# A change to a kernel

A Trainium2 kernel in raw Bass. Each change is traced through the code before it is run; then its result is given, and at the end why.

## The inputs

From the reference program:

~~~python
kernel_name = 'mk_seq_preln_d1_jaxref_r4_f01435'
_drawn_inputs = setup_inputs
def setup_inputs(seed: int=0):
    np.random.seed(seed)
    _w = jnp.asarray
    def _L0_attn_setup():
        import jax, jax.numpy as jnp
        import numpy as np
        BLOCK_H = 32
        BLOCK_W = 32
        N_FEAT = 1024
        K_FEAT = 1024
        key = jax.random.key(seed)
        k1, k2, k3 = jax.random.split(key, 3)
        data = jax.random.normal(k1, (4, 256, K_FEAT), dtype=jnp.float32)
        weight = jax.random.normal(k2, (N_FEAT, K_FEAT), dtype=jnp.float32) * 0.02
        nb, kb = (N_FEAT // BLOCK_H, K_FEAT // BLOCK_W)
        block_pattern = jax.random.randint(k3, (nb, kb), 0, 2, dtype=jnp.int32)
        mask = jnp.repeat(jnp.repeat(block_pattern, BLOCK_H, axis=0), BLOCK_W, axis=1)
        return {'data': data, 'weight': weight, 'mask': mask}
    _L0_attn_in = _L0_attn_setup()
    def _L0_ffn_setup():
        import jax, jax.numpy as jnp
        import numpy as np
        TOP_K = 2
        key = jax.random.key(seed)
        k0, k1, k2 = jax.random.split(key, 3)
        B, S, D, H, E = (4, 512, 1024, 1024, 8)
        sc = 1.0 / np.sqrt(D).astype(np.float32)
        x = jax.random.normal(k0, (B, S, D), dtype=jnp.float32)
        W_gate = jax.random.normal(k1, (D, E), dtype=jnp.float32) * sc
        b_gate = jnp.zeros((E,), dtype=jnp.float32)
        W_e = jax.random.normal(k2, (E, D, H), dtype=jnp.float32) * sc
        b_e = jnp.zeros((E, H), dtype=jnp.float32)
        return {'x': x, 'W_gate': W_gate, 'b_gate': b_gate, 'W_e': W_e, 'b_e': b_e}
    _L0_ffn_in = _L0_ffn_setup()
    _d = {'L0_attn_data': _L0_attn_in['data'], 'L0_attn_weight': _L0_attn_in['weight'], 'L0_attn_mask': _L0_attn_in['mask'], 'L0_ffn_W_gate': _L0_ffn_in['W_gate'], 'L0_ffn_b_gate': _L0_ffn_in['b_gate'], 'L0_ffn_W_e': _L0_ffn_in['W_e'], 'L0_ffn_b_e': _L0_ffn_in['b_e']}
    _x0 = _d['L0_attn_data']
    _d['L0_attn_data'] = jax.random.normal(jax.random.fold_in(jax.random.key(seed), 1), (4, 512, 1024), dtype=_x0.dtype)
    del _x0
    return _d
def setup_inputs(seed=0):
    import zlib
    import numpy as np
    out = dict(_drawn_inputs(seed))
    spreads = {'L0_ffn_b_gate': (0.0, 0.1), 'L0_ffn_b_e': (0.0, 0.1)}
    factors = {}
    for name, (base, spread) in spreads.items():
        noise = np.random.default_rng([zlib.crc32(name.encode()), seed]).standard_normal(out[name].shape)
        drawn = base * np.exp(spread * noise) if base else spread * noise
        out[name] = jnp.asarray(drawn.astype(out[name].dtype))
    for name, factor in factors.items():
        out[name] = (out[name] * factor).astype(out[name].dtype)
    return out
~~~

## The kernel

This version passes the check below. Parts that the changes do not touch are left out, as marked.

~~~python
from contextlib import ExitStack
import concourse.bass as bass
from concourse import mybir
F32 = mybir.dt.float32
F32R = mybir.dt.float32r
F16 = mybir.dt.float16
BF16 = mybir.dt.bfloat16
I32 = mybir.dt.int32
U16 = mybir.dt.uint16
ALU = mybir.AluOpType
ACT = mybir.ActivationFunctionType
AX = mybir.AxisListType
P = 128
EPS = 1e-5
TOP_K = 2
HI, LO = 0, 1
PASSES = [(HI, HI), (HI, LO), (LO, HI)]
# ... lines 18 to 21 left out
def build(nc, data, weight, w_gate, b_gate, w_e, b_e, data_t, weight_t, mask_blocks, out):
    N_TOK, D = data.shape
    N_EXP, _, H = w_e.shape
    KT = D // P
    NB = N_TOK // P
    HALF = 512
    NH = H // HALF
    NT = D // P
    SUB = 32
    NSUB = D // SUB
    JB = N_TOK // P
# ... lines 33 to 37 left out
    FIRST = 4
# ... lines 39 to 41 left out
    SURE = N_BLOCKS - 3
    FEW = 16
    assert (SNAP + 1) * P * TOP_K >= EARLY * P * N_EXP and SNAP < NB - 3
    assert TAIL < SURE and N_EXP % 2 == 0 and JB == 2 * N_EXP
    assert D == 1024 and H == D and weight.shape == (D, D) and NC == P and N_EXP == 8
# ... lines 47 to 52 stand in the diff
        x2_planes = nc.dram_tensor("x2_planes", (N_TOK, 2 * D), U16, kind="Internal").ap()
        cursor = [(nc.sbuf_base + 63) // 64 * 64]
        def at(name, shape, dt, offset):
            return nc.alloc_sbuf_tensor_at(name, shape, dt, offset=offset)
        def sb(name, shape, dt):
# ... lines 58 to 61 left out
            t = at(name, shape, dt, cursor[0])
            cursor[0] += (size + 31) // 32 * 32
            return t
        slot_base = cursor[0]
        slots = sb("slots", [P, 2, 2, KT, H], F32R)
        slot_bytes = 2 * KT * H * 4
        w_stage = at("w_stage", [P, NT, D], F32, slot_base)
# ... lines 69 to 75 stand in the diff
        bias_offset = cursor[0]
        planes = [at("planes_even", [P, 2, D], U16, raw_offset), at("planes_odd", [P, 2, D], U16, bias_offset + H * 4)]
        bias_slot = sb("bias_slot", [P, 2, H], F32)
        xb = sb("xb", [P, 2, D], F32)
        xr_offset = cursor[0]
        xr = sb("xr", [P, 2, D], F32)
        x3 = [at("x3_0", [P, 3, KT, P], BF16, slot_base + 6 * KT * H), at("x3_1", [P, 3, KT, P], BF16, slot_base + 6 * KT * H + 6 * D),
              at("x3_2", [P, 3, KT, P], BF16, cursor[0])]
        xT = sb("xT", [P, 2, 2, KT, P], F32R)
        x2 = sb("x2", [P, 2, D], F32)
# ... lines 86 to 89 left out
        ones16 = sb("ones16", [P, P], F16)
# ... lines 91 to 102 left out
        fold = diagonal[:, 0:2 * N_EXP]
# ... lines 104 to 107 left out
        row_hot = sb("row_hot", [P, N_EXP, P], F16)
        gates = sb("gates", [P, KT, 32], F32)
        gated = sb("gated", [P, P], F32)
# ... lines 111 to 114 left out
        end, cursor[0] = cursor[0], rows_b_offset
# ... lines 116 to 127 left out
        cursor[0] = end
        kept = sb("kept", [P, NB], F32)
# ... lines 130 to 184 left out
        end, cursor[0] = cursor[0], xr_offset
# ... lines 186 to 215 left out
        through = sb("through", [P, N_EXP], I32)
# ... lines 217 to 224 left out
        assert cursor[0] <= xr_offset + D * 4 and end <= nc.sbuf_usable_end
        turned = [at("turned_even", [P, 2 * KT, P], U16, routing_offset), at("turned_odd", [P, 2 * KT, P], U16, xr_offset + D * 4)]
        def flat(block):
            return block.rearrange("p k t -> p (k t)")
        def rows_of(b, cols=slice(0, D)):
            return (rows_a[:, cols], rows_b[:, cols], x2[:, 0, cols], x2[:, 1, cols])[ring_of(b)]
        def resid(t, cols=slice(0, D)):
            if t < FIRST:
                return w_stage[:, 2 + t, cols]
            return (xr[:, 0, cols], x2T[:].rearrange("p k t -> p (k t)")[:, cols], xr[:, 1, cols])[t % 3]
        def uses_of(ring, t):
            return len([u for u in range(FIRST, t) if u % 3 == ring])
        def raw_t(t):
            place = {2: 0, 3: 1, 4: 6, 5: 7}.get(t)
            return xb[:, t % 2, :] if place is None else w_stage[:, place, :]
        spread = row_hot[:].rearrange("p e r -> p (e r)").rearrange("p (r q) -> p r q", q=P)
        sum_row = raw[:, 1, :]
        diagonals = bias_slot[:, 1, :].rearrange("p (r n) -> p r n", n=P)
        def tok_col(b):
            return tok_early[:, b:b + 1] if b < EARLY else tok_of[:, b - EARLY:b - EARLY + 1]
# ... lines 245 to 252 stand in the diff
        psU = psG[:, 256:512]
        def psB(c):
            at_col = 256 + NSUB * (c // 2)
# ... lines 256 to 262 stand in the diff
        psV = psG[:, 72:72 + N_EXP]
# ... lines 264 to 270 stand in the diff
            return ctx.enter_context(nc.semaphore(name))
        def even_odd(name):
            return [sem(name + "_even"), sem(name + "_odd")]
        s_first, s_const, s_vconst = sem("s_first"), sem("s_const"), sem("s_vconst")
        s_wg, s_bg = sem("s_wg"), sem("s_bg")
        s_spare = sem("s_spare")
        s_w = [sem(f"s_w{r}") for r in range(NT)]
        s_m = [sem(f"s_m{r}") for r in range(NT)]
        l_x, l_raw, l_bias = (even_odd(n) for n in ("l_x", "l_raw", "l_bias"))
        l_x0 = [sem(f"l_x0_{t}") for t in range(FIRST + 2)]
        l_xr0 = [sem(f"l_xr0_{t}") for t in range(FIRST)]
        l_x1f = sem("l_x1f")
        s_r = [sem(f"s_r{r}") for r in range(NT)]
        l_xr, l_x1 = ([sem(f"{n}_{i}") for i in range(3)] for n in ("l_xr", "l_x1"))
        l_w0 = [sem(f"l_w0_{kt}") for kt in range(KT)]
        l_x2, l_add = (even_odd(n) for n in ("l_x2", "l_add"))
        l_gather = [sem(f"l_gather{i}") for i in range(3)]
        l_planes_in = even_odd("l_planes_in")
        c_sum, c_blocks, c_blocks_n, c_wlo = sem("c_sum"), sem("c_blocks"), sem("c_blocks_n"), sem("c_wlo")
        c_spread, c_spread_n, c_repeat = sem("c_spread"), sem("c_spread_n"), sem("c_repeat")
        c_masked, c_whi, c_rows = sem("c_masked"), sem("c_whi"), sem("c_rows")
        c_diag, c_sums, c_srow = sem("c_diag"), sem("c_sums"), sem("c_srow")
        c_cor, c_sown, c_shift = sem("c_cor"), sem("c_sown"), sem("c_shift")
        c_top4, c_place = sem("c_top4"), sem("c_place")
        c_mean1, c_sq1, c_t1, c_xhi, c_xlo = sem("c_mean1"), sem("c_sq1"), sem("c_t1"), sem("c_xhi"), sem("c_xlo")
        c_mm, c_res, c_st2, c_ln2 = sem("c_mm"), sem("c_res"), sem("c_st2"), sem("c_ln2")
        c_rs1, c_rs2 = sem("c_rs1"), sem("c_rs2")
# ... lines 298 to 303 stand in the diff
        c_turn, c_rhi, c_rlo, c_half = sem("c_turn"), sem("c_rhi"), sem("c_rlo"), sem("c_half")
        c_out, c_seed, c_bits = sem("c_out"), sem("c_seed"), sem("c_bits")
        c_first, c_pick = sem("c_first"), sem("c_pick")
        c_pace = sem("c_pace")
        l_tail = [sem(f"l_tail{i}") for i in range(N_BLOCKS - SURE)]
        c_w3, c_x3 = sem("c_w3"), sem("c_x3")
        c_order, c_expert, c_cols = sem("c_order"), sem("c_expert"), sem("c_cols")
        c_planes, c_clear = sem("c_planes"), sem("c_clear")
        l_turn = even_odd("l_turn")
        l_planes = even_odd("l_planes")
        c_tok_half = sem("c_tok_half")
        ST, TOP, PLACE, HOT, RS1, RS2, GATES = 3, 11, 4, 3, 2, 4, 5
# ... lines 316 to 353 left out
        def group_of(t):
            return t - FIRST + 1
        def x_side(t):
            return psT[:, 0, :, :] if t == NB else raw_t(t).rearrange("p (k t) -> p k t", t=P)
# ... lines 358 to 364 left out
        def _(eng):
            def load_x(t):
                if t in (2, 3, 4, 5):
                    eng.wait_ge(c_wlo, {2: 1, 3: 2, 4: 7, 5: 8}[t])
                elif t in (6, 7):
                    eng.wait_ge(c_xlo, t - 5)
# ... lines 371 to 377 stand in the diff
                if t < FIRST:
                    eng.wait_ge(c_wlo, 3 + t)
                elif t >= FIRST + 3:
# ... lines 381 to 383 left out
                eng.dma_start(resid(t), data[t * P:(t + 1) * P, :]).then_inc(landed, 16)
            def load_mask(c):
                eng.dma_start(mask_stage[:, c, :], mask_blocks[c * P:(c + 1) * P, :]).then_inc(s_m[c], 16)
            def load_wt(c):
                eng.dma_start(w_stage[:, c, :], weight_t[c * P:(c + 1) * P, :]).then_inc(s_w[c], 16)
# ... lines 389 to 391 left out
            def store_x1(t):
                if t < FIRST:
                    eng.wait_ge(c_cor, NH * (t + 1))
                else:
                    eng.wait_ge(c_res, NH * (t + 1))
                eng.dma_start(out[t * P:(t + 1) * P, :], resid(t)).then_inc(l_x1f if t < FIRST else l_x1[t % 3], 16)
# ... lines 398 to 492 left out
        def _(eng):
            def one_pass(i, psum, p, moving, seeded=False):
                a, b = PASSES[i]
                for kt in range(KT):
                    last = eng.matmul(psum, xT[:, p, a, kt, :], moving(b, kt), start=(i == 0 and kt == 0 and not seeded),
                                      stop=(i == len(PASSES) - 1 and kt == KT - 1), skip_group_check=seeded)
                return last
            def products(psum, p, moving, seeded=False):
                for i in range(len(PASSES)):
                    last = one_pass(i, psum, p, moving, seeded)
                return last
            def w_half(n):
                return lambda part, kt: wT[:, part, kt, n * HALF:(n + 1) * HALF]
# ... lines 506 to 512 left out
            def spread_n():
# ... lines 514 to 516 left out
                for r in range(NT):
                    last = eng.matmul(psD[:, r * NSUB:(r + 1) * NSUB], spread[:, r, :], blocks_n[:].rearrange("p c g -> p (c g)"),
                                      start=True, stop=True)
                last.then_inc(c_spread_n, 1)
            def chunk(i, c, t):
                part_x, part_w = PASSES[i]
                for n in range(NH):
                    mm = eng.matmul(acc(t, n), xT[:, t, part_x, c, :], wT[:, part_w, c, n * HALF:(n + 1) * HALF],
                                    start=(i == 0 and c == 0), stop=(i == 1 and c == KT - 1))
                    if i == 1 and c == KT - 1:
                        mm.then_inc(c_mm, 1)
            def chunk_hh(c, t):
                eng.wait_ge(c_whi, c + 1)
                eng.wait_ge(c_xhi, t + 1)
                chunk(0, c, t)
            def chunk_lh(c, t):
                eng.wait_ge(c_xlo, t + 1)
                chunk(2, c, t)
# ... lines 535 to 540 stand in the diff
                if n == 0 and i == 2:
                    eng.wait_ge(c_xlo, t + 1)
                if i == 0 and t == FIRST - 1:
# ... lines 544 to 550 stand in the diff
                for i in range(len(PASSES)):
                    project_pass(t, n, i)
            def enqueue(t):
# ... lines 554 to 556 left out
                for e in range(N_EXP):
                    last = eng.matmul(psQ[:, e * JB:(e + 1) * JB], row_hot[:, e, :], blk_tok[:, e, :],
                                      start=(t == 0 and e == 0), stop=(t == NB - 1), skip_group_check=True)
                last.then_inc(c_ids, 1)
            def warm(n):
                for _ in range(n):
                    eng.matmul(psT[:, 1, 0, :], ones16[:], tri[:], start=True, stop=True)
            def fold_w(r):
# ... lines 565 to 567 left out
                for q in range(N_QUART):
                    last = eng.matmul(psF[32 * q:32 * q + N_EXP, :], wg[:, r, :], row_stage[:, r, q * QUARTER:(q + 1) * QUARTER],
                                      start=(r == 0), stop=(r == NT - 1))
                if r == NT - 1:
                    last.then_inc(c_fold, 1)
            def row_of_sums(n):
                eng.wait_ge(c_diag, PAIR * (n + 1))
                eng.wait_ge(c_res, NH + n + 1)
                eng.matmul(psT[:, 0, PAIR * n:PAIR * (n + 1), :].rearrange("p r n -> p (r n)"), ones[:],
                           diagonals[:, PAIR * n:PAIR * (n + 1), :].rearrange("p r n -> p (r n)"),
                           start=True, stop=True).then_inc(c_sums, 1)
            def gate(t):
                if t == 0:
                    eng.wait_ge(c_gw, GATES)
                else:
                    eng.wait_ge(c_gated, t)
                for kt in range(KT):
                    q = kt % N_QUART
                    last = eng.matmul(psG[32 * q:32 * q + 32, 0:P], gates[:, kt, :], raw_t(t)[:, kt * P:(kt + 1) * P],
                                      start=(kt < N_QUART), stop=(kt >= KT - N_QUART))
                last.then_inc(c_gate, 1)
            def logits(t):
# ... lines 590 to 600 stand in the diff
            warm(WARM[1])
            chunk_hh(0, 0)
# ... lines 603 to 657 left out
            def positions_first():
# ... lines 659 to 664 left out
                for s in range(FIRST):
                    last = eng.matmul(psN4[:, 1, 0:N_EXP], ones16[:], chosen4[:, s, :], start=(s == 0), stop=(s == FIRST - 1),
                                      skip_group_check=True)
                last.then_inc(c_pos, 1)
            def positions(t):
                g = group_of(t)
                eng.wait_ge(c_top, TOP * (g - 1) + 10)
                eng.wait_ge(c_place, PLACE * (g - 1) + 2)
                eng.matmul(psN[:, 0, :], tri[:], chosen[:], start=True, stop=True)
                eng.matmul(psN[:, 1, :], ones16[:], chosen[:], start=True, stop=True).then_inc(c_pos, 1)
# ... lines 675 to 694 left out
            for c in range(QUARTER // P):
                last = eng.transpose(psU[:, c * P:(c + 1) * P], foldedT[:, c * P:(c + 1) * P], ident[:])
            last.then_inc(c_unfold, 1)
            project_pass(3, 1, 0)
            eng.wait_ge(c_part, 2)
            eng.matmul(psW, ones[:], wg_part[:], start=True, stop=True)
            eng.matmul(psV, ones[:], fold_part[:], start=True, stop=True).then_inc(c_unfold, 1)
            project_pass(3, 1, 1)
            gate(0)
            project_pass(3, 1, 2)
            logits(0)
            gate(1)
            project_pass(4, 0, 0)
            logits(1)
            gate(2)
            project_pass(4, 0, 1)
# ... lines 711 to 751 stand in the diff
            project_pass(7, 1, 2)
            def transpose_rows(b):
# ... lines 754 to 756 left out
                elif b == 1:
                    eng.wait_ge(c_xlo, NB + 1)
                elif b == 2:
# ... lines 760 to 762 left out
                for kt in range(KT):
                    place = psT[:, turn_bank(b), kt, :]
                    rows = rows_of(b, slice(kt * P, (kt + 1) * P))
                    last = eng.matmul(place, rows, ident[:], start=kt % (KT // 2) == 0, stop=True, is_transpose=True,
                                      skip_group_check=True)
# ... lines 768 to 782 stand in the diff
                    project_half(i, 1)
            def early_half(b, n, passes):
                moving = lambda part, kt: slots[:, 0, part, kt, n * HALF:(n + 1) * HALF]
                for i in passes:
                    last = one_pass(i, psO[:, n, :], b % 2, moving, True)
                return last
# ... lines 789 to 801 left out
            eng.matmul(psG[:, 16:17], ahead[:], act_c16[:, 0:1], start=True, stop=True).then_inc(c_tab_p, 1)
# ... lines 803 to 808 left out
            eng.matmul(psG[:, 64:64 + N_LATE], queueT[:], pick[:], start=True, stop=True).then_inc(c_tab_p, 1)
            early_half(1, 0, (1,))
            eng.wait_ge(c_tab_d, 9)
            eng.matmul(psM, ones16[:], meta_in[:], start=True, stop=True).then_inc(c_tab_p, 1)
# ... lines 813 to 819 left out
            for b in range(EARLY, SURE):
# ... lines 821 to 826 left out
                for n in range(NH):
                    cols = slice(n * HALF, (n + 1) * HALF)
                    eng.wait_ge(c_seed, NH * b + n + 1)
                    moving = lambda part, kt: slots[:, bass.ds(s, 1), part, kt, cols].rearrange("p a n -> p (a n)")
                    for i in range(len(PASSES)):
                        if n == 0 and i == len(PASSES) - 1:
                            eng.wait_ge(c_rlo, b)
                        last = one_pass(i, psO[:, n, :], b % 2, moving, True)
# ... lines 835 to 837 left out
            def column_pass(i, n, b):
                piece_x, piece_w = TERMS[i]
                width = eng.shape_register(0)
                for kt in range(KT):
                    last = eng.matmul(result(b, n).shape_from_register(width), x3[b - SURE][:, piece_x, kt, :],
# ... lines 843 to 848 left out
            for b in range(SURE, N_BLOCKS):
                eng.move_shape([eng.shape_register(0)], [[(1, columns[b - SURE])]])
                for n in range(NH):
                    eng.wait_ge(c_seed, NH * b + n + 1)
                    for i in range(len(TERMS)):
                        if n == 0 and i in X3_READY:
                            eng.wait_ge(c_x3, X3 * (b - SURE) + X3_READY[i])
                        last = column_pass(i, n, b)
                    last.then_inc(c_half, 1)
        @block.scalar
        def _(eng):
            def x_hi(t):
                if t == NB:
                    eng.wait_ge(c_t1, 1)
                elif t < FIRST + 2:
# ... lines 864 to 866 left out
                if t >= 2:
                    eng.wait_ge(c_mm, NH * (t - 1))
                eng.activation(xT[:, t % 2, HI, :, :], x_side(t), ACT.Copy).then_inc(c_xhi, 1)
            def block_sums(c):
# ... lines 871 to 873 left out
                eng.activation(rows_a[:], mask_stage[:, c, :], ACT.Copy, accum_out=block_sum[:, c:c + 1]).then_inc(c_sum, 1)
                eng.wait_ge(c_sum, c + 1)
                if c == 0:
                    eng.wait_ge(c_prep, 1)
# ... lines 878 to 884 stand in the diff
                else:
                    eng.wait_ge(l_xr[t % 3], 16 * ((t - FIRST) // 3 + 1))
# ... lines 887 to 892 left out
                eng.activation(junk(t), resid(t), ACT.Copy, scale=-1.0 / D, accum_out=minus_mean1[:, t:t + 1]).then_inc(c_mean1, 1)
            def junk(t):
                return rows_a[:] if t < FIRST else psT[:, 0, :, :].rearrange("p k t -> p (k t)")
            def square1(t):
                eng.wait_ge(c_mean1, t + 1)
                eng.activation(junk(t), resid(t), ACT.Square, bias=minus_mean1[:, t:t + 1],
# ... lines 899 to 902 left out
            def sum_diagonal(r):
                eng.wait_ge(c_rows, r + 1)
                eng.activation(diagonals[:, r, :], ident[:], ACT.Copy, scale=row_sum[:, r:r + 1]).then_inc(c_diag, 1)
            def copy_sums():
                eng.wait_ge(c_sums, NH)
                eng.activation(sum_row, psT[:, 0, :, :].rearrange("p k t -> p (k t)"), ACT.Copy).then_inc(c_srow, 1)
            def fold_out():
                eng.wait_ge(c_fold, 1)
                eng.activation(foldedT[:], psF, ACT.Copy).then_inc(c_fold_out, 1)
            def seed_mean(t, n):
                if n == 0:
# ... lines 914 to 921 stand in the diff
                    eng.wait_ge(c_logit, t)
                eng.activation(gated[:], psG[:, 0:P], ACT.Copy).then_inc(c_gated, 1)
            def split_planes(t):
                eng.wait_ge(c_ln2, t + 1)
                if t == 0:
                    eng.wait_ge(s_spare, 16)
                elif t == 1:
# ... lines 929 to 931 left out
                eng.activation(planes[t % 2][:], x2[:, t % 2, :].bitcast(U16).rearrange("p (d h) -> p h d", h=2), ACT.Copy).then_inc(c_planes, 1)
            def norm2(t):
# ... lines 934 to 937 left out
                eng.activation(x2[:, t % 2, :], resid(t), ACT.Identity,
                               bias=shift2[:, t:t + 1], scale=inverse2[:, t:t + 1]).then_inc(c_ln2, 1)
            eng.wait_ge(c_prep, 1)
            eng.activation(spread.rearrange("p r (g s) -> p (r g) s", s=SUB),
                           diagonal[:].unsqueeze(2).to_broadcast([P, NSUB, SUB]), ACT.Copy).then_inc(c_repeat, 1)
# ... lines 943 to 982 left out
            square1(4)
            mean1(5)
# ... lines 985 to 1011 stand in the diff
            seed_mean(6, 1)
# ... lines 1013 to 1025 stand in the diff
            split_planes(6)
            def seed_half(b, slot, n):
                cols = slice(n * HALF, (n + 1) * HALF)
                if b > 0:
                    eng.wait_ge(c_out, NH * (b - 1) + n + 1)
                else:
                    eng.wait_ge(c_res, NH * (NB - 1) + n + 1)
                if b < EARLY:
                    bias = bias_slot[:, 0, cols]
                else:
                    bias = bias_slot[:, bass.ds(slot, 1), cols].rearrange("p a n -> p (a n)")
                eng.activation(psO[:, n, :], bias, ACT.Copy).then_inc(c_seed, 1)
            for i in range(LOOP, NB + 1):
                if i + 1 < NB:
                    x_hi(i + 1)
                if i < NB:
                    seed_mean(i, 1)
# ... lines 1043 to 1050 left out
                    split_planes(i - 1)
                if i < NB:
                    for kt in HI0_AT.get(i, ()):
# ... lines 1054 to 1064 stand in the diff
                if i < NB:
                    split_planes(i - 1)
            def turn_rows(b):
                eng.wait_ge(l_planes_in[b % 2], 16 * plane_rows_of(b))
                k = turns_of_dma(b)
                if k == 1:
                    eng.wait_ge(l_x1[2], 16 * uses_of(2, NB))
# ... lines 1072 to 1079 stand in the diff
                    eng.wait_ge(c_rhi, 2 * block_turned(k - 2))
                eng.dma_start_transpose(turned_by(b), rows_of(b).bitcast(U16)).then_inc(l_turn[k % 2], 16)
            def join_rows(b):
# ... lines 1083 to 1086 left out
                elif b == LAST:
                    eng.wait_ge(c_x3, X3_TAKEN)
                joined = eng.activation(joined_rows(b).bitcast(U16).rearrange("p (x h) -> p h x", h=2),
                                        turned_by(b).rearrange("p (h k) t -> p h (k t)", h=2), ACT.Copy)
# ... lines 1091 to 1096 left out
                eng.activation(xT[:, b % 2, HI, :, :], x2T[:], ACT.Copy).then_inc(c_rhi, 1)
            def rows_hi(b):
# ... lines 1099 to 1101 left out
                else:
                    eng.wait_ge(c_mm, NH * NB)
                eng.activation(xT[:, b % 2, HI, :, :], psT[:, turn_bank(b), :, :], ACT.Copy).then_inc(c_rhi, 1)
# ... lines 1105 to 1108 left out
                eng.activation(x2T[:], psT[:, turn_bank(b), :, :], ACT.Copy).then_inc(c_rhi, 1)
# ... lines 1110 to 1163 left out
        def _(eng):
# ... lines 1165 to 1169 left out
            eng.memset(gates[:, :, 2 * N_EXP:], 0.0).then_inc(c_gw, 1)
# ... lines 1171 to 1177 left out
            def stats2_half(t, n):
                if t < FIRST:
                    eng.wait_ge(c_cor, NH * t + n + 1)
                else:
                    eng.wait_ge(c_res, NH * t + n + 1)
                if n == 0 and t > 0:
                    eng.wait_ge(c_st2, ST * t)
                eng.bn_stats(st[:, n, :], resid(t, slice(n * HD, (n + 1) * HD))).then_inc(c_st2, 1)
# ... lines 1186 to 1190 left out
            def x_lo(t):
                eng.wait_ge(c_xhi, t + 1)
                eng.tensor_tensor(xT[:, t % 2, LO, :, :], x_side(t), xT[:, t % 2, HI, :, :].bitcast(F32),
                                  ALU.subtract).then_inc(c_xlo, 1)
            def residual(t, n):
                cols = slice(n * HALF, (n + 1) * HALF)
# ... lines 1197 to 1204 stand in the diff
                    eng.wait_ge(c_srow, 1)
                    eng.wait_ge(c_shift, t + 1)
                eng.wait_ge(c_res, NH * t + n + 1)
                eng.scalar_tensor_tensor(resid(t, cols), sum_row[:, cols], shift1[:, t:t + 1], resid(t, cols),
                                         ALU.mult, ALU.add).then_inc(c_cor, 1)
# ... lines 1210 to 1222 stand in the diff
                eng.wait_ge(c_rs2, RS2 * t + 3)
                eng.scalar_tensor_tensor(logit[:], share[:], inverse2[:, t:t + 1], bg[:], ALU.mult, ALU.add).then_inc(c_top, 1)
                eng.wait_ge(c_top, base + 4)
                mine = logit[:].unsqueeze(2).to_broadcast([P, N_EXP, N_EXP])
                other = logit[:].unsqueeze(1).to_broadcast([P, N_EXP, N_EXP])
                eng.tensor_tensor(eq[:], other, mine, ALU.is_equal).then_inc(c_top, 1)
                eng.tensor_tensor(gt[:], other, mine, ALU.is_gt).then_inc(c_top, 1)
                eng.wait_ge(c_top, base + 5)
                eng.tensor_tensor(eq[:], eq[:], tri_e[:], ALU.mult).then_inc(c_top, 1)
                eng.wait_ge(c_top, base + 7)
                eng.tensor_tensor(gt[:], gt[:], eq[:], ALU.add).then_inc(c_top, 1)
                eng.wait_ge(c_top, base + 8)
                eng.tensor_reduce(rank[:], gt[:], AX.X, ALU.add).then_inc(c_top, 1)
                eng.wait_ge(c_top, base + 9)
                eng.wait_ge(c_pos, g)
                if t >= FIRST + 2:
                    eng.wait_ge(c_hot, HOT * (t - 1))
                eng.tensor_tensor(chosen[:], rank[:], two[:], ALU.is_lt).then_inc(c_top, 1)
                eng.wait_ge(c_top, base + 10)
                eng.tensor_tensor(chosen_tok[:, t % 2, :], chosen[:], tok_of_block[:, t:t + 1].to_broadcast([P, N_EXP]), ALU.mult).then_inc(c_top, 1)
            def hots(t, pos_r, pos_j, toks):
# ... lines 1244 to 1248 left out
                eng.tensor_tensor(row_hot[:], lane[:].unsqueeze(1).to_broadcast([P, N_EXP, P]),
# ... lines 1250 to 1252 left out
            def take_places(t):
                g = group_of(t)
                base = PLACE * g
                eng.wait_ge(c_pos, g + 1)
                eng.wait_ge(c_place, base)
# ... lines 1258 to 1260 left out
                eng.wait_ge(c_place, base + 1)
# ... lines 1262 to 1403 left out
            def split_chunk(e, kt):
# ... lines 1405 to 1407 left out
                eng.tensor_copy(slots[:, e % 2, HI, kt, :], raw[:, kt % 2, :]).then_inc(c_split, 1)
                eng.wait_ge(c_split, c + 1)
                eng.tensor_tensor(slots[:, e % 2, LO, kt, :], raw[:, kt % 2, :],
                                  slots[:, e % 2, HI, kt, :].bitcast(F32), ALU.subtract).then_inc(c_split, 1)
            FAR = 3.0e38
            def mask_w(c):
                eng.wait_ge(c_spread, c + 1)
                eng.wait_ge(s_w[c], 16)
                rows = w_stage[:, c, :].rearrange("p (g s) -> p g s", s=SUB)
                eng.scalar_tensor_tensor(rows, psB(c).unsqueeze(2).to_broadcast([P, NSUB, SUB]), 0.0, rows,
# ... lines 1418 to 1423 left out
            def gate_columns():
                eng.wait_ge(s_wg, 16)
                eng.tensor_reduce(wg_part[:], wg[:].rearrange("p k e -> p e k"), AX.X, ALU.add).then_inc(c_part, 1)
                eng.tensor_copy(gates[:, :, 0:N_EXP], wg[:]).then_inc(c_gw, 1)
            def fold_parts():
                eng.wait_ge(c_unfold, 1)
                folded = psU.rearrange("p (c q x) -> p q c x", q=N_QUART, x=32)[:, :, :, 0:N_EXP]
                eng.tensor_copy(gates[:, :, N_EXP:2 * N_EXP].rearrange("p (q c) e -> p q c e", q=N_QUART), folded).then_inc(c_gw, 1)
                eng.wait_ge(c_gw, 3)
                eng.tensor_reduce(fold_part[:], gates[:, :, N_EXP:2 * N_EXP].rearrange("p k e -> p e k"), AX.X, ALU.add).then_inc(c_part, 1)
            def fold_centre():
                eng.wait_ge(c_unfold, 2)
                eng.tensor_copy(wg_sum[:], psW).then_inc(c_gw, 1)
# ... lines 1437 to 1445 stand in the diff
                rows = row_stage[:, r, :].rearrange("p (g s) -> p g s", s=SUB)
                keep = psD[:, r * NSUB:(r + 1) * NSUB].unsqueeze(2).to_broadcast([P, NSUB, SUB])
                eng.scalar_tensor_tensor(rows, rows, 1.0, keep, ALU.mult, ALU.mult, accum_out=row_sum[:, r:r + 1]).then_inc(c_rows, 1)
# ... lines 1449 to 1498 left out
            correct(2, 1)
            stats2_half(1, 0)
# ... lines 1501 to 1506 stand in the diff
            stats2_half(2, 0)
            stats2_half(2, 1)
# ... lines 1509 to 1514 stand in the diff
            top2_first()
            residual(4, 1)
            x_lo(6)
            stats2_half(4, 1)
            stats2(4)
            places_first()
            hots_first(0)
            top2(4)
            residual(5, 0)
            stats2_half(5, 0)
            take_places(4)
            hots_first(1)
            residual(5, 1)
            stats2_half(5, 1)
            x_lo(7)
            stats2(5)
            hots_first(2)
            top2(5)
            residual(6, 0)
            stats2_half(6, 0)
            hots_first(3)
            place_hots(4)
            take_places(5)
            residual(6, 1)
            stats2_half(6, 1)
            stats2(6)
            place_hots(5)
            x_lo(8)
            residual(7, 0)
            top2(6)
            stats2_half(7, 0)
            take_places(6)
            place_hots(6)
            for i in range(LOOP, NB + 1):
                residual(i - 1, 1)
                stats2_half(i - 1, 1)
                stats2(i - 1)
                top2(i - 1)
                if i + 1 < NB:
                    x_lo(i + 1)
# ... lines 1555 to 1564 left out
            eng.wait_ge(c_place, PLACE * group_of(NB - 1) + 2)
# ... lines 1566 to 1578 left out
            eng.tensor_copy(act_col[:, 1:2], psG[:, 16:17]).then_inc(c_tab_d, 1)
# ... lines 1580 to 1588 left out
            eng.tensor_scalar(empty[:], psG[:, 64:64 + N_LATE], 0.0, spare[:, 0:1], ALU.is_equal, ALU.mult).then_inc(c_tab_d, 1)
# ... lines 1590 to 1650 left out
            for kt in range(KT):
                chunk = raw[:, kt % 2, :]
                high, low = (slots[:, (N_EXP - 1) % 2, part, kt, :].bitcast(F32) for part in (HI, LO))
                done = W3_OPS * kt
# ... lines 1655 to 1668 left out
            for b in range(SURE, N_BLOCKS):
                done = X3 * (b - SURE)
# ... lines 1671 to 1682 left out
        def _(eng):
# ... lines 1684 to 1688 left out
            eng.affine_select(out=ident[:], in_=ident[:], pattern=[[-1, P]], compare_op=ALU.not_equal, fill=1.0,
                              base=0, channel_multiplier=1).then_inc(s_first, 1)
            g4 = group[:].rearrange("p (g s) -> p g s", s=SUB)
            eng.affine_select(out=g4, in_=g4, pattern=[[-SUB, P // SUB], [0, SUB]], compare_op=ALU.is_ge, fill=0.0,
                              base=0, channel_multiplier=1).then_inc(s_first, 1)
            eng.affine_select(out=tri[:], in_=tri[:], pattern=[[1, P]], compare_op=ALU.is_ge, fill=0.0,
                              base=-1, channel_multiplier=-1).then_inc(s_first, 1)
            eng.wait_ge(s_first, 7)
            eng.affine_select(out=g4, in_=g4, pattern=[[SUB, P // SUB], [0, SUB]], compare_op=ALU.is_ge, fill=0.0,
                              base=SUB - 1, channel_multiplier=-1).then_inc(s_first, 1)
# ... lines 1699 to 1708 left out
            eng.affine_select(out=upto[:], in_=upto[:], pattern=[[JB, N_EXP]], compare_op=ALU.is_ge, fill=0.0,
                              base=JB - 1, channel_multiplier=-1).then_inc(s_const, 1)
            eng.affine_select(out=tri_e[:], in_=tri_e[:], pattern=[[1, N_EXP], [-1, N_EXP]], compare_op=ALU.is_ge,
                              fill=0.0, base=-1, channel_multiplier=0).then_inc(s_const, 1)
            eng.affine_select(out=own[:], in_=own[:], pattern=[[-JB, N_EXP]], compare_op=ALU.is_ge, fill=0.0,
                              base=0, channel_multiplier=1).then_inc(s_const, 1)
            eng.wait_ge(s_const, 11)
            eng.affine_select(out=own[:], in_=own[:], pattern=[[JB, N_EXP]], compare_op=ALU.is_ge, fill=0.0,
                              base=JB - 1, channel_multiplier=-1).then_inc(s_const, 1)
# ... lines 1718 to 1845 left out
def kernel(**inputs):
# ... lines 1847 to 1850 left out
    B, S, D = inputs["L0_attn_data"].shape
# ... lines 1852 to 1871 left out
~~~

## The check

Each version is built for the chip and then run in the instruction-level simulator with its race detector on. The run must end, and the outputs must be finite and agree with the reference within bounds. A version can fail by a data race, a semaphore race, a deadlock, NaN or inf, wrong values, a read of memory that it has not written, or a refusal by the build. The simulator fills memory that was never written with NaN and refuses most reads of bytes that still belong to an earlier tile. The race detector takes semaphore waits and drains, with what follows from them, as order. Queue order serves between TensorE's matmuls and transposes, except in the row-tile case below; on another engine it does not order a compute instruction's write after an earlier compute instruction's read, whatever the distance. It also counts as data races, when nothing orders them, two engines on one PSUM bank and 32-partition quadrant, reads included; two matmuls from different row tiles of one tiling mode into one bank and quadrant; and two Pool instructions in which different Q7 cores both read or both write the same 16 partitions, the cores being counted from each operand's start partition. A wait on an engine's compute instruction covers its earlier compute instructions. Most reads of SBUF or PSUM bytes last written under another tensor's name are refused, padding included.

## Change 1, to the kernel above

~~~diff
--- before.py
+++ after.py
@@ -47,6 +47,9 @@
     HD = D // 2
     N_QUART = 4
     QUARTER = D // N_QUART
+    GC = 2 * N_EXP
+    DG = D + GC
+    SIDE = HALF // 2
     ctx = ExitStack()
     with ctx:
         x2_rows = nc.dram_tensor("x2_rows", (N_TOK, D), F32, kind="Internal").ap()
@@ -69,7 +72,8 @@
         mask_stage = at("mask_stage", [P, NT, D], I32, slot_base + NT * D * 4)
         row_stage = at("row_stage", [P, NT, D], F32, slot_base + NT * D * 4)
         w0_stage = at("w0_stage", [P, KT, H], F32, slot_base + slot_bytes // 2)
-        wT = at("wT", [P, 2, KT, D], F32R, slot_base + slot_bytes)
+        wT = at("wT", [P, 2, KT, DG], F32R, slot_base + slot_bytes)
+        cursor[0] += 2 * KT * GC * 4
         w3 = at("w3", [P, 3, KT, H], BF16, slot_base)
         raw_offset = cursor[0]
         raw = sb("raw", [P, 2, H], F32)
@@ -245,8 +249,9 @@
         def ps(name, shape, dt=F32):
             return ctx.enter_context(nc.psum_tensor(name, shape, dt))
         psT = ps("psT", [P, 2, KT, P])
-        psO = ps("psO", [P, NH, HALF])
-        psG = ps("psG", [P, HALF])
+        psOG = ps("psOG", [P, NH + 1, HALF])
+        psO = psOG[:, 0:NH, :]
+        psG = psOG[:, NH, :]
         psS = ps("psS", [P, HALF])
         psN = psS[:, 0:2 * N_EXP].rearrange("p (a e) -> p a e", e=N_EXP)
         psF = psS[:, 0:QUARTER]
@@ -256,7 +261,11 @@
             return (psG, psS)[c % 2][:, at_col:at_col + NSUB]
         psD = psG[:, QUARTER:2 * QUARTER]
         psN4 = psS[:, 0:2 * FIRST * N_EXP].rearrange("p (a x) -> p a x", a=2)
+        def two_sides(half):
+            return half.rearrange("p (a c) -> p a c", a=2)
         def acc(t, n):
+            if t >= FIRST and n == 1:
+                return sides
             if t in (1, 2):
                 return psT[:, t - 1, n * KT // 2:(n + 1) * KT // 2, :].rearrange("p k t -> p (k t)")
             return psO[:, n, :]
@@ -264,7 +273,9 @@
         psW = psG[:, 64:64 + N_EXP]
         psM = psS[:, 128:128 + N_LATE + N_EXP]
         psQT = psS[:, 256:256 + P]
-        psL = psT[:, 1, KT // 2, 0:2 * N_EXP]
+        psL = psG[:, SIDE:SIDE + GC]
+        psR = psG[:, 0:SIDE + GC]
+        sides = psOG[:, 1:NH + 1, 0:SIDE]
         psL4 = psT[:, 1, KT // 2, 0:2 * N_EXP * FIRST].rearrange("p (t a) -> p t a", t=FIRST)
         psQ = psT[:, 1, 0, :]
         def sem(name):
@@ -298,6 +309,7 @@
         c_prep, c_part, c_fold, c_gw = sem("c_prep"), sem("c_part"), sem("c_fold"), sem("c_gw")
         c_fold_out, c_unfold = sem("c_fold_out"), sem("c_unfold")
         c_gate, c_gated, c_logit = sem("c_gate"), sem("c_gated"), sem("c_logit")
+        c_gate_hi, c_gate_lo, c_open, c_zero = sem("c_gate_hi"), sem("c_gate_lo"), sem("c_open"), sem("c_zero")
         c_top, c_pos, c_hot, c_ids, c_queue = sem("c_top"), sem("c_pos"), sem("c_hot"), sem("c_ids"), sem("c_queue")
         c_tab_d, c_tab_p = sem("c_tab_d"), sem("c_tab_p")
         c_hi0, c_lo0, c_split = sem("c_hi0"), sem("c_lo0"), sem("c_split")
@@ -371,7 +383,6 @@
                     eng.wait_ge(c_gate, t - 5)
                 elif t >= 8:
                     eng.wait_ge(c_xlo, t - 1)
-                    eng.wait_ge(c_gate, t - 1)
                 landed = l_x0[t] if t < FIRST + 2 else l_x[t % 2]
                 eng.dma_start(raw_t(t), data_t[t]).then_inc(landed, 16)
             def load_rows(t):
@@ -535,6 +546,18 @@
             def chunk_hl(c, t):
                 eng.wait_ge(c_wlo, c + 1)
                 chunk(1, c, t)
+            def sides_pass(i, p):
+                part_x, part_w = PASSES[i]
+                for kt in range(KT):
+                    done = i == len(PASSES) - 1 and kt == KT - 1
+                    eng.matmul(psO[:, 1, 0:SIDE], xT[:, p, part_x, kt, :], wT[:, part_w, kt, HALF:HALF + SIDE],
+                               start=False, stop=done, skip_group_check=True)
+                    last = eng.matmul(psR, xT[:, p, part_x, kt, :], wT[:, part_w, kt, HALF + SIDE:DG],
+                                      start=False, stop=done, skip_group_check=True)
+                return last
+            def open_side():
+                eng.wait_ge(c_gated, FIRST)
+                eng.matmul(psR, ones16[:], row_hot[:].rearrange("p e r -> p (e r)")[:, 0:SIDE + GC], start=True, stop=True).then_inc(c_open, 1)
             def project_pass(t, n, i):
                 if n == 0 and i == 0:
                     eng.wait_ge(c_xhi, t + 1)
@@ -544,7 +567,14 @@
                     eng.wait_ge(c_res, n + 1)
                 if i == 0 and t >= FIRST:
                     eng.wait_ge(c_sown, NH * (t - FIRST) + n + 1)
-                last = one_pass(i, acc(t, n), t % 2, w_half(n), t >= FIRST)
+                if i == 0 and t >= FIRST and n == 1:
+                    if t == FIRST:
+                        eng.wait_ge(c_gate_lo, 1)
+                    eng.wait_ge(c_zero, t - FIRST + 1)
+                if t >= FIRST and n == 1:
+                    last = sides_pass(i, t % 2)
+                else:
+                    last = one_pass(i, acc(t, n), t % 2, w_half(n), t >= FIRST)
                 if i == len(PASSES) - 1:
                     last.then_inc(c_mm, 1)
             def project_half(t, n):
@@ -590,11 +620,7 @@
                 eng.wait_ge(c_gated, t + 1)
                 if t == 0:
                     eng.wait_ge(c_res, 3 * NH)
-                if t == FIRST:
-                    eng.wait_ge(c_top4, 2)
-                elif t > FIRST:
-                    eng.wait_ge(c_top, TOP * (t - FIRST - 1) + 2)
-                eng.matmul(psL4[:, t, :] if t < FIRST else psL, gated[:], fold, start=True, stop=True).then_inc(c_logit, 1)
+                eng.matmul(psL4[:, t, :], gated[:], fold, start=True, stop=True).then_inc(c_logit, 1)
             eng.wait_ge(s_first, NFIRST)
             warm(WARM[0])
             spread_k(0)
@@ -711,41 +737,35 @@
             project_pass(4, 0, 2)
             gate(3)
             logits(2)
+            logits(3)
+            open_side()
             project_pass(4, 1, 0)
-            gate(4)
             project_pass(4, 1, 1)
-            logits(3)
             project_pass(4, 1, 2)
             project_pass(5, 0, 0)
             project_pass(5, 0, 1)
-            logits(4)
             positions_first()
             project_pass(5, 0, 2)
-            gate(5)
             project_pass(5, 1, 0)
             enqueue(0)
             project_pass(5, 1, 1)
             positions(4)
             project_pass(5, 1, 2)
-            logits(5)
             project_pass(6, 0, 0)
             enqueue(1)
             project_pass(6, 0, 1)
             project_pass(6, 0, 2)
             enqueue(2)
-            gate(6)
             project_pass(6, 1, 0)
             project_pass(6, 1, 1)
             positions(5)
             project_pass(6, 1, 2)
             enqueue(3)
-            logits(6)
             project_pass(7, 0, 0)
             enqueue(4)
             project_pass(7, 0, 1)
             project_pass(7, 0, 2)
             enqueue(5)
-            gate(7)
             project_pass(7, 1, 0)
             project_pass(7, 1, 1)
             positions(6)
@@ -768,15 +788,12 @@
                 last.then_inc(c_t1 if b == 0 else c_turn, 1)
             eng.sem_inc(c_half, NH)
             for i in range(LOOP, NB + 1):
-                logits(i - 1)
                 if i < NB:
                     project_half(i, 0)
                 if i + 1 == NB:
                     transpose_rows(0)
                 if i - 2 < NB - 1:
                     enqueue(i - 2)
-                if i < NB:
-                    gate(i)
                 if i - 1 < NB - 1:
                     positions(i - 1)
                 if i < NB:
@@ -878,7 +895,7 @@
                 eng.activation(blocks_k[:, c, :], diagonal[:], ACT.Copy, scale=block_sum[:, c:c + 1]).then_inc(c_blocks, 1)
             def w_hi(c):
                 eng.wait_ge(c_masked, c + 1)
-                eng.activation(wT[:, HI, c, :], w_stage[:, c, :], ACT.Copy).then_inc(c_whi, 1)
+                eng.activation(wT[:, HI, c, 0:D], w_stage[:, c, :], ACT.Copy).then_inc(c_whi, 1)
             def mean1(t):
                 if t < FIRST:
                     eng.wait_ge(l_xr0[t], 16)
@@ -914,8 +931,14 @@
                     eng.wait_ge(c_srow, 1)
                     eng.wait_ge(c_mean1, t + 1)
                 eng.wait_ge(c_res, NH * (t - 1) + n + 1)
-                eng.activation(psO[:, n, :], sum_row[:, n * HALF:(n + 1) * HALF], ACT.Copy,
+                if n == 1 and t == FIRST:
+                    eng.wait_ge(c_open, 1)
+                own_row = sum_row[:, n * HALF:(n + 1) * HALF]
+                eng.activation(acc(t, n), two_sides(own_row) if n == 1 else own_row, ACT.Copy,
                                scale=minus_mean1[:, t:t + 1]).then_inc(c_sown, 1)
+            def gate_hi():
+                eng.wait_ge(c_gw, GATES)
+                eng.activation(wT[:, HI, :, D:DG], gates[:, :, 0:GC], ACT.Copy).then_inc(c_gate_hi, 1)
             def gate_out(t):
                 eng.wait_ge(c_gate, t + 1)
                 if t > 0:
@@ -985,27 +1008,26 @@
             square1(5)
             norm2(0)
             split_planes(0)
+            gate_hi()
             gate_out(0)
             seed_mean(4, 0)
             gate_out(1)
             x_hi(5)
-            seed_mean(4, 1)
             gate_out(2)
             norm2(1)
+            gate_out(3)
+            seed_mean(4, 1)
             mean1(6)
             split_planes(1)
-            gate_out(3)
             seed_mean(5, 0)
             square1(6)
             norm2(2)
             split_planes(2)
-            gate_out(4)
             norm2(3)
             x_hi(6)
             split_planes(3)
             seed_mean(5, 1)
             norm2(4)
-            gate_out(5)
             seed_mean(6, 0)
             split_planes(4)
             x_hi(7)
@@ -1013,13 +1035,11 @@
             mean1(7)
             square1(7)
             norm2(5)
-            gate_out(6)
             seed_mean(7, 0)
             split_planes(5)
             x_hi(8)
             seed_mean(7, 1)
             norm2(6)
-            gate_out(7)
             mean1(8)
             square1(8)
             seed_mean(8, 0)
@@ -1054,11 +1074,10 @@
                         eng.wait_ge(l_w0[kt], 16)
                         if kt == 0:
                             eng.wait_ge(l_x1f, 16 * FIRST)
-                            eng.wait_ge(c_gate, FIRST + 2)
+                            eng.wait_ge(c_gate, FIRST)
                             eng.wait_ge(c_xlo, FIRST + 2)
                             eng.wait_ge(c_ln2, FIRST)
                         eng.activation(slots[:, 0, HI, kt, :], w0_stage[:, kt, :], ACT.Copy).then_inc(c_hi0, 1)
-                    gate_out(i)
                 if i + 1 < NB:
                     stats1(i + 1)
                     seed_mean(i + 1, 0)
@@ -1072,8 +1091,9 @@
                     eng.wait_ge(c_ln2, NB)
                 elif k == 2:
                     eng.wait_ge(c_ids, NB)
-                    eng.wait_ge(c_gate, NB)
-                    eng.wait_ge(c_logit, NB)
+                    eng.wait_ge(c_gate, FIRST)
+                    eng.wait_ge(c_logit, FIRST)
+                    eng.wait_ge(c_gate_lo, 1)
                     eng.wait_ge(c_sums, NH)
                     eng.wait_ge(c_unfold, 2)
                 else:
@@ -1197,8 +1217,8 @@
                 if n == 0:
                     eng.wait_ge(c_rs1, RS1 * (t + 1))
                 eng.wait_ge(c_mm, NH * t + n + 1)
-                eng.scalar_tensor_tensor(resid(t, cols), acc(t, n), kept[:, t:t + 1], resid(t, cols),
-                                         ALU.mult, ALU.add).then_inc(c_res, 1)
+                rows = two_sides(resid(t, cols)) if t >= FIRST and n == 1 else resid(t, cols)
+                eng.scalar_tensor_tensor(rows, acc(t, n), kept[:, t:t + 1], rows, ALU.mult, ALU.add).then_inc(c_res, 1)
             def correct(t, n):
                 cols = slice(n * HALF, (n + 1) * HALF)
                 if n == 0:
@@ -1210,13 +1230,15 @@
             def top2(t):
                 g = group_of(t)
                 base = TOP * (g - 1)
-                eng.wait_ge(c_logit, t + 1)
+                eng.wait_ge(c_mm, NH * (t + 1))
                 if g > 1:
                     eng.wait_ge(c_top, base)
                 eng.tensor_tensor(share[:], psL[:, N_EXP:2 * N_EXP], kept[:, t:t + 1].to_broadcast([P, N_EXP]), ALU.mult).then_inc(c_top, 1)
                 eng.wait_ge(c_top, base + 1)
                 eng.tensor_tensor(logit[:], share[:], psL[:, 0:N_EXP], ALU.add).then_inc(c_top, 1)
                 eng.wait_ge(c_top, base + 2)
+                if t + 1 < NB:
+                    eng.memset(psL, 0.0).then_inc(c_zero, 1)
                 eng.wait_ge(c_rs2, RS2 * t + 2)
                 eng.scalar_tensor_tensor(share[:], wg_sum[:], drop2[:, t:t + 1], logit[:], ALU.mult, ALU.add).then_inc(c_top, 1)
                 eng.wait_ge(c_top, base + 3)
@@ -1437,9 +1459,15 @@
                 eng.wait_ge(c_part, 2)
                 eng.scalar_tensor_tensor(gates[:, :, N_EXP:2 * N_EXP], psV.unsqueeze(1).to_broadcast([P, KT, N_EXP]), -1.0 / D,
                                          gates[:, :, N_EXP:2 * N_EXP], ALU.mult, ALU.add).then_inc(c_gw, 1)
+            def gate_lo():
+                eng.wait_ge(c_gate_hi, 1)
+                eng.tensor_tensor(wT[:, LO, :, D:DG], gates[:, :, 0:GC], wT[:, HI, :, D:DG].bitcast(F32), ALU.subtract).then_inc(c_gate_lo, 1)
+            def open_zero():
+                eng.wait_ge(c_open, 1)
+                eng.memset(psL, 0.0).then_inc(c_zero, 1)
             def w_lo(c):
                 eng.wait_ge(c_whi, c + 1)
-                eng.tensor_tensor(wT[:, LO, c, :], w_stage[:, c, :], wT[:, HI, c, :].bitcast(F32), ALU.subtract).then_inc(c_wlo, 1)
+                eng.tensor_tensor(wT[:, LO, c, 0:D], w_stage[:, c, :], wT[:, HI, c, 0:D].bitcast(F32), ALU.subtract).then_inc(c_wlo, 1)
             def mask_rows(r):
                 eng.wait_ge(c_spread_n, 1)
                 eng.wait_ge(s_r[r], 16)
@@ -1501,6 +1529,7 @@
             stats2_half(1, 1)
             stats2(1)
             residual(3, 1)
+            gate_lo()
             correct(3, 0)
             correct(3, 1)
             x_lo(5)
@@ -1509,6 +1538,7 @@
             stats2(2)
             stats2_half(3, 0)
             stats2_half(3, 1)
+            open_zero()
             stats2(3)
             residual(4, 0)
             stats2_half(4, 0)
~~~

### Trace

1. Hunks in order.
- Constants: GC=16, DG=1040, SIDE=256.
- `wT` rows widen to 1040 columns and `cursor` moves by 1024 bytes.
- psO and psG become views of one `psOG` of three banks: 0 and 1 are psO, 2 is psG.
- `acc(t, 1)` for t>=4 is `sides` = `psOG[:, 1:3, 0:256]`. `psL` becomes psG columns 256:272 and `psR` psG columns 0:272.
- New semaphores are c_gate_hi, c_gate_lo, c_open and c_zero.
- `load_x` for t>=8 loses its c_gate wait.
- New PE code is `sides_pass` and `open_side`, with new waits in `project_pass`. `logits` covers only t<4.
- gate(4) onward and logits(4) onward leave the PE program.
- ScalarE: `w_hi` is sliced, `seed_mean` writes `sides` for n=1, `gate_hi` is new, `gate_out` stays for t<4.
- The w0 and turn waits fall to FIRST, with c_gate_lo added to the latter.
- VectorE: `residual` uses a two-sided view, `top2` waits on c_mm and clears psL, and `gate_lo` and `open_zero` are new.

2. Space of `wT`. It starts at slot_base+65536 and takes 2*8*1040*4 = 66560 bytes, ending at slot_base+132096. `slots` ends at slot_base+131072, and the cursor moves 1024 beyond that, so `raw` starts exactly at the end. The growth is 1 KiB; the total cannot be formed from the printed lines.

3. PSUM. psT has 4 banks, psOG 3 and psS 1, which makes 8. Each psOG row is 2 KiB. The matmul into `psO[:, 1, 0:SIDE]` stays in bank 1, and `psR` (272 columns) stays in bank 2. The moving operand `wT[..., 768:1040]` has 272 columns, which matches. The ScalarE and VectorE operands over `sides` keep partitions in dim 0 and are fp32.

4. Are the gate columns of `wT` written before they are read? `gate_hi` waits `c_gw` 5 and writes HI. `gate_lo` waits c_gate_hi and writes LO. The (4,1) pass waits `c_gate_lo` 1, which closes both parts.

5. Accumulate bits in psG. Every matmul of `sides_pass` has `start=False`, so bits must be set on columns 0:256, where the seed is to be added to; columns 256:272 are cleared to zero first, which is right with the bits set or clear. `open_side` runs with `start=True` over exactly psR on all four quadrants, after `c_gated` 4. gate(3), the last gate, precedes it. The next printed matmul into psG with a start is `psG[:, 16:17]` in the table phase. In psO bank 1, acc(3,1) set all 512 columns and nothing clears them before the seeded blocks. The Trainium skill's PSUM page says engine writes leave the bits alone, so seeds are accumulated onto.

6. `open_side` reads `row_hot[..., 0:272]`. Those bytes come from the `spread` activation, a view of the same tensor, counted by c_repeat, and hold finite values. Can hots_first(0) overwrite them early? It follows `places_first()`, whose printed counterpart positions_first comes after open_side on PE; the waits of places_first itself are left out. The written values vanish under the seed and the memset anyway.

7. Deadlock around group 4. ScalarE: gate_hi, gate_out(0), seed_mean(4,0), gate_out(1), x_hi(5), gate_out(2), norm2(1), gate_out(3), seed_mean(4,1). PE: (4,0) passes, gate(3), logits(2), logits(3), open_side, (4,1). gate_out(3) needs gate(3) and logits(2), both before logits(3). VectorE `open_zero` needs c_open and stands before residual(4,0); nothing up to open_side needs residual(4,0). No cycle appears.

8. Removed waits. `load_x(8)` reuses xb of t=6: `c_xlo` 7 covers x_lo(6) and thus x_hi(6), and gate(6) no longer reads it. w0 chunks over w_stage places 6 and 7 need raw_t(4) and raw_t(5) finished, which `c_xlo` 6 gives. Both hold.

9. PE against VectorE on psL. For t=5, PE waits c_zero 2, issued in top2(4) after the share and logit ops that read psL, at `c_top` base+2. So the next (t+1,1) passes follow the reads and the memset. For t=15 no memset is issued and no pass waits for one.

10. ScalarE against VectorE on bank psG. Previously psL lay in psT and the seed of n=1 lay in psO alone. Now `seed_mean(4, 1)` writes `sides`, including psG columns 0:256 on 128 partitions. Its waits are `c_res` 8 (residual(3,1)) and `c_open` 1. `open_zero` on VectorE does `eng.wait_ge(c_open, 1)` and `eng.memset(psL, 0.0)`, writing psG columns 256:272 on the same partitions. Is either ordered after the other? seed_mean waits on no c_zero. VectorE before open_zero waits on c_open, c_cor and c_xhi-type counts from before seed_mean(4,1), never on c_sown. Earlier ScalarE commands (gate_out(3), norm2(1)) wait on c_gate, c_logit and stats of tile 1, all issued before open_zero. Both are released by the same c_open increment. The columns are disjoint, yet the bank and all four quadrants are shared; the PSUM page of the Trainium skill says ScalarE and VectorE collide there, even on disjoint columns.

11. Does the same happen each tile? seed_mean(5,1) waits `c_res` NH*4+2 = 10, that is residual(4,1). VectorE then runs x_lo(6), stats2_half, stats2(4), places_first, hots_first(0), and only then top2(4), which reads psL in psG twice and clears it. ScalarE reaches seed_mean(5,1) after norm2(3), x_hi(6) and split_planes(3), which depend on earlier tiles. norm2(4) comes after it. Nothing makes the seed wait for c_top or c_zero, and top2(4) waits `c_mm` 10, not c_sown. In the loop, seed_mean(i,1) waits residual(i-1,1), while top2(i-1) follows residual(i-1,1) on VectorE, so the pattern recurs.

12. Remaining: residual(t,1) reads both banks after `c_mm`, and the seed of the next tile follows through c_res. The table matmul into psG depends on data of top2(15), which follows its psL reads.

13. Weighing. Arithmetic, bits and slots appear sound. The first fault met is the unordered pair seed_mean(4,1) and open_zero on bank psG, then each seed_mean(t+1,1) against top2(t). No wait joins them on any schedule, so the forecast is a PSUM bank race.

Verdict before the run: it fails with a data race (chance of passing: 6 in 100).

### Result

The version failed with a data race.

~~~text
PsumBankConflict: PSUM bank conflict (core 0): Activation WRITE(psOG) and the earlier DVE WRITE(psOG) both use PSUM bank 6, partitions 0-31, and nothing orders them: the earlier instruction is DVE instruction #76 and engine Activation is only synchronized with DVE instructions through #66.
Prior Instruction I-14778 : DVE Memset wait:S[c_open]>=1 out=[dt.float32@psOG_set+1280:[[1536, 128], [1, 16]]] mode=Const constant=0  update:S[c_zero]++1
Current Instruction I-12637 : ACT Activation wait:S[c_open]>=1 out=[dt.float32@psOG_set+512:[[1536, 128], [512, 2], [1, 256]]] in=[dt.float32@raw_56_set+1536:[[2048, 128], [1, 512]], 0, dt.float32@minus_mean1_109_set+4:[[16, 128], [1, 1]], 0] func=ActivationFunctionType.Copy  update:S[c_sown]++1
~~~

## Trying a fix

Step 10 found this pair: Memset I-14778, DVE #76, and Activation I-12637, ordered only through #66, share bank 6 after `c_open`. Step 11 repeats it with `top2`. The seed needs `c_zero` at `t - FIRST + 1`; waiting there covers every tile's psL reads and clear.

~~~diff
--- before.py
+++ after.py
@@ -932,6 +932,6 @@
                     eng.wait_ge(c_mean1, t + 1)
                 eng.wait_ge(c_res, NH * (t - 1) + n + 1)
-                if n == 1 and t == FIRST:
-                    eng.wait_ge(c_open, 1)
+                if n == 1:
+                    eng.wait_ge(c_zero, t - FIRST + 1)
                 own_row = sum_row[:, n * HALF:(n + 1) * HALF]
                 eng.activation(acc(t, n), two_sides(own_row) if n == 1 else own_row, ACT.Copy,
~~~

`open_zero` gives count 1 and `top2(t)` count t-2, so `seed_mean(t, 1)` follows the previous reads and clear; `c_open` is implied through `open_zero`. The new risk is a deadlock, but the printed VectorE work before each clear needs only earlier ScalarE work, such as `x_hi(6)` before `seed_mean(5, 1)`. Left-out loop lines, or precision of the split gate columns, could still hide a second fault. Chance of passing: 77 in 100.

The patched version passed the check.

The run confirms that the patched lines end without a race or deadlock and with values in bounds; the patched version was not run on a chip. The wait is real order and cures the fault. It gives up the overlap of each n=1 seed with VectorE's work up to the clear, and no part of the change. "covers every tile's psL reads and clear" misses `top2(15)`, which clears nothing and precedes no `seed_mean`.

## Why change 1 failed

One PSUM bank and 32-partition quadrant serves one engine at a time, even for disjoint columns. The check counts this as a data race, and the Trainium skill's PSUM page gives the rule. Before the change the n=1 seed lay in `psO` alone and `psL` in `psT`, so the two never shared a bank. By that page a run on a chip goes wrong if the accesses overlap in time: error 1004 and mostly dropped writes (not run).

The trace in hindsight. The trace's forecast was right, and step 10 decided it; its `c_res` 8 recounts. One phrase in it is false: "VectorE before open_zero waits on c_open". The only VectorE wait on `c_open` is inside `open_zero` itself; this does not alter the finding. Step 10 also rests partly on the left-out waits of `norm2`, and the message's #66 settles that none of them reaches the memset. Step 11's later pairs, `seed_mean(t+1, 1)` against the psL reads and memset of `top2(t)`, are not in the message, which names one pair only; the patched version orders them by the same `c_zero` wait. Step 12's table order and step 6's `places_first` waits rest on left-out lines.

To carry over. When a change brings accesses of different engines into one PSUM bank and 32-partition quadrant, list every TensorE, ScalarE and VectorE access there and find a wait, or a chain of waits, that orders each pair from two engines, even for disjoint columns; two instructions released by the same semaphore count are not ordered with each other by that count.
